# A change to a kernel

A Trainium2 kernel in raw Bass. Each change is traced through the code before it is run; then its result is given, and at the end why.

## The inputs

From the reference program:

~~~python
kernel_name = 'mk_gnn_ffn_d2_gnn_r8_1ed52c'
~~~

The reference program's inputs, by name, type and shape:

~~~text
x: float32 [6250, 256]
src: int32 [106250]
dst: int32 [106250]
edge_weight: float32 [106250]
L0_gnn_W6: float32 [256, 256]
L0_gnn_b6: float32 [256]
L0_gnn_W7: float32 [256, 256]
L0_gnn_b7: float32 [256]
L0_gnn_Wp: float32 [256, 256]
L0_gnn_bp: float32 [256]
L0_ffn_Wr: float32 [256, 8]
L0_ffn_br: float32 [8]
L0_ffn_W1: float32 [8, 256, 512]
L0_ffn_b1: float32 [8, 512]
L0_ffn_W2: float32 [8, 512, 256]
L0_ffn_b2: float32 [8, 256]
L0_ffn_gamma: float32 [256]
L0_ffn_beta: float32 [256]
L1_gnn_W1: float32 [256, 256]
L1_gnn_b1: float32 [256]
L1_gnn_W2: float32 [256, 256]
L1_gnn_b2: float32 [256]
L1_ffn_gate_w: float32 [256, 8]
L1_ffn_gate_b: float32 [8]
L1_ffn_w1: float32 [8, 256, 1024]
L1_ffn_b1: float32 [8, 1024]
L1_ffn_w2: float32 [8, 1024, 256]
L1_ffn_b2: float32 [8, 256]
~~~

## The kernel

This version passes the check below. Parts that the changes do not touch are left out, as marked.

~~~python
import concourse.bass as bass
from concourse import mybir
from contextlib import ExitStack
N = 6250
D = 256
NE = 106250
P = 128
NT = -(-N // P)
# ... lines 9 to 16 stand in the diff
ROW1 = D + 4
Q = 4
RS_ = 8
PX = (NT - 1) * D // (Q * ROW1)
ROUND = RS_ + PX
PXT = -(-PX * Q * ROW1 // D)
NB = -(-NE // (P * P))
# ... lines 24 to 30 stand in the diff
HIGH = NP // LOW
NPW = NP + W
# ... lines 33 to 36 left out
assert FIRST + LAP * NI + 4 + U <= NBT
NG = -(-NE // (P * P)) * P // Q
BK = 4
EC = NB * P
E0, F0 = 8, 512
E1, F1 = 8, 1024
# ... lines 43 to 52 stand in the diff
KS = 18
SL = KS * P
# ... lines 55 to 58 left out
UNITS = -(-NLT // 2)
PARTED = KS // 4 + 1
RK = 4
C3 = 3
NGK = 124
# ... lines 64 to 93 left out
class Count:
    def __init__(self, sem, base=0):
        self.sem, self.base, self.k, self.i, self.per = sem, base, 0, None, 0
# ... lines 97 to 111 left out
def gnn_ffn(nc, x, src, dst, edge_weight, W6, b6, W7, b7, Wp, bp, Wr, br, W1a, b1a, W2a, b2a, gamma, beta,
            G1, g1, G2, g2, gate_w, gate_b, w1, b1, w2, b2, out):
    f32, i32, u32, i16, bf16 = (mybir.dt.float32, mybir.dt.int32, mybir.dt.uint32, mybir.dt.int16, mybir.dt.bfloat16)
    ALU, ACT, AX, ENG = mybir.AluOpType, mybir.ActivationFunctionType, mybir.AxisListType, mybir.EngineType
    def ts(t, w):
        return bass.ds(t * w, w)
    def a_node(t):
        return t.with_bounds(min_val=0, max_val=N)
    tab1 = nc.dram_tensor("tab1", [NP, ROW1], f32).ap()
# ... lines 121 to 128 stand in the diff
    tab1_v = tab1.rearrange("(h l) d -> l h d", l=LOW)
    ctx = ExitStack()
    with ctx:
        def sb(name, shape, dt=f32):
            return ctx.enter_context(nc.sbuf_tensor(name, shape, dt))
        def sem(name):
            return ctx.enter_context(nc.semaphore(name))
        X = sb("X", [P, NT * D])
        ACC = sb("ACC", [P, (NT + 1) * D])
        WORK = sb("WORK", [P, 14912])
        SRC = sb("SRC", [P, EC], i32)
        DST = sb("DST", [P, EC])
        HSB = sb("HSB", [P, 8 * D])
        EW, NRM, BC = HSB[:, 0:EC], HSB[:, EC:2 * EC], HSB[:, 2 * EC:2 * EC + D]
        assert 2 * EC + D == 8 * D and KS == 18
        XIN = sb("XIN", [P, U * D])
# ... lines 145 to 152 left out
        TRI = sb("TRI", [P, P])
# ... lines 154 to 157 left out
        IDX = sb("IDX", [P, Q], i32)
        IOTA = sb("IOTA", [P, P], i16)
        VALID = sb("VALID", [P, NT])
        MV = sb("MV", [P, NT * 2])
        RS = sb("RS", [P, NT])
# ... lines 163 to 166 left out
        R7 = sb("R7", [P, U])
# ... lines 168 to 175 stand in the diff
        PRD = sb("PRD", [P, 4 * Q])
# ... lines 177 to 180 left out
        NMR = sb("NMR", [P, NT])
# ... lines 182 to 191 left out
        OPR = CNT
# ... lines 193 to 199 stand in the diff
        B1L = sb("B1L", [P, E1 * FC1])
        PSA = ctx.enter_context(nc.psum_tensor("PSA", [P, 8 * 512], f32))
        PS = [PSA[:, b * 512:(b + 1) * 512] for b in range(8)]
# ... lines 203 to 250 left out
        RSL, NEG = WORK[:, 13952:13953], WORK[:, 13953:13954]
# ... lines 252 to 293 left out
        LOH = [[WORK[:, o + k * P:o + (k + 1) * P].bitcast(bf16) for k in range(2)] for o in (D2, D3)]
        UNH = [[WORK[:, o + D + k * D:o + D + (k + 1) * D].bitcast(bf16) for k in range(2)] for o in (D2, D3)]
# ... lines 296 to 321 left out
        H1 = WORK[:, 0:FC1 * CAP]
        XT1 = WORK[:, 7824:7824 + KC * CAP]
        YS = WORK[:, 9780:9780 + 2 * RB * D]
        W1L = ACC[:, 0:2 * KC * F1]
        W2L = ACC[:, 4096:4096 + 2 * FC1 * D]
        RBF = ACC[:, 8192:8192 + 2 * RB * ROW1]
# ... lines 328 to 338 stand in the diff
        OH = WORK[:, GY:GY + NY]
        RESET = [WORK[:, GY + NY + k * 128:GY + NY + (k + 1) * 128] for k in range(2)]
        LG = WORK[:, GY + NY + 256:GY + NY + 256 + NT * EM]
        GZ = GY + NY + 256 + NT * EM
# ... lines 343 to 351 stand in the diff
        s_meta, s_metad, s_metal = sem("chunk_ends_ready"), sem("chunk_ends_stored"), sem("chunk_ends_loaded")
# ... lines 353 to 360 left out
        s_din, s_dibd = sem("incoming_degrees_ready"), sem("degrees_spread")
# ... lines 362 to 368 stand in the diff
        s_xin, s_xtp, s_xt = sem("tile_in"), sem("tile_transposed"), sem("transposed_tile_copied")
# ... lines 370 to 373 left out
        s_row = [sem(f"rows_gathered_{q}") for q in range(RS_)]
        s_rx = [sem(f"first_rows_or_token_rows_gathered_{q}") for q in range(PX)]
# ... lines 376 to 388 left out
        s_tt, s_ft = sem("sums_transposed"), sem("transposed_sums_copied")
# ... lines 390 to 393 left out
        s_v7, s_d7 = sem("variances_of_7"), sem("deviations_of_7")
# ... lines 395 to 411 stand in the diff
        block = ctx.enter_context(nc.Block())
# ... lines 413 to 419 stand in the diff
            n = BEGIN[layer] + g
# ... lines 421 to 423 left out
        TURNS = turn_of(1, NGR - 1) + 1
# ... lines 425 to 434 left out
        def wait_rows(engine, layer, g):
            if in_x(layer, g):
                engine.wait_ge(s_rx[slot_of(layer, g)], 16 * Q * (g // ROUND + 1))
            elif layer >= 2:
                k, q = late_turn(layer, g)
# ... lines 440 to 445 stand in the diff
            return v.rearrange("p (t e) -> p t e", e=E1)
        def by_block(v):
            return v.rearrange("p (c n) -> p c n", c=KC)
        def window_count(engine, g):
            return nc.values_load_multi_w_load_instructions(
                EXTRA[0:1, bass.ds(g, 1)], engines=(engine,), min_val=0, max_val=NP // W,
# ... lines 452 to 488 left out
        def group_of(i):
            return [i0 <= i < i1 for i0, i1 in GROUPS].index(True)
# ... lines 491 to 512 left out
        def _(sp):
# ... lines 514 to 578 left out
            for sb_t, dr in ((BA, b6), (BC, bp), (GAM, gamma), (BET, beta)):
                sp.dma_start(sb_t[:, :], dr.rearrange("(a d) -> a d", a=1).to_broadcast([P, D])).then_inc(s_par, 16)
            sp.dma_start(GBS[:, :], gate_b.rearrange("(a d) -> a d", a=1).to_broadcast([P, E1])).then_inc(s_par, 16)
            sp.dma_start(WRS[:, :].rearrange("p (k e) -> p k e", k=KC),
                         Wr.rearrange("(k p) e -> p k e", p=P)).then_inc(s_par, 16)
            sp.dma_start(GWS[:, :].rearrange("p (k e) -> p k e", k=KC)[:, :, 0:E1],
                         gate_w.rearrange("(k p) e -> p k e", p=P)).then_inc(s_par, 16)
            sp.dma_start(SM[0:1, 8:8 + E0], br.rearrange("(a e) -> a e", a=1)).then_inc(s_par, 16)
            with nc.allow_non_contiguous_dma(reason="256 elements, once"):
                sp.dma_start(B7C[:, :], b7.rearrange("(c p) -> p c", p=P)).then_inc(s_par, 16)
            store_table(TAB1, tab1)
# ... lines 590 to 599 stand in the diff
                        .then_inc(s_b1, 16)
            sp.wait_ge(s_din, 1)
            sp.dma_start(degrees_d, DEGROW[:, 0:NP]).then_inc(s_cst, 16)
            sp.wait_ge(s_cst, 16)
            sp.dma_start(DIB[:, 0:NP], degrees_d[0:1, :].to_broadcast([P, NP])).then_inc(s_dibd, 16)
# ... lines 605 to 620 left out
            with sp.If(window_count(ENG.SP, NG + 1) > 0):
# ... lines 622 to 625 left out
                sp.dma_start(X[0:LAST, full * D:NT * D], x[full * P:N, :]).then_inc(s_rs, 16)
# ... lines 627 to 631 left out
            for k, e in enumerate(chosen):
                sp.dma_start(W1S[:, k * KC * F0:(k + 1) * KC * F0].rearrange("p (k f) -> p k f", k=KC),
                             W1a[bass.ds(e, 1), :, :].rearrange("e (k p) f -> p (e k) f", p=P)).then_inc(s_fw, 16)
# ... lines 635 to 637 left out
            for k, e in enumerate(chosen):
                sp.dma_start(W2S[:, k * FC0 * D:(k + 1) * FC0 * D].rearrange("p (k f) -> p k f", k=FC0),
                             W2a[bass.ds(e, 1), :, :].rearrange("e (k p) f -> p (e k) f", p=P)).then_inc(s_fl, 16)
                sp.dma_start(B2P[:, k * D:(k + 1) * D], b2a[bass.ds(e, 1), :].to_broadcast([P, D])).then_inc(s_fl, 16)
# ... lines 642 to 650 left out
            for sb_t, dr in ((BA, g1), (BB, g2)):
                sp.dma_start(sb_t[:, :], dr.rearrange("(a d) -> a d", a=1).to_broadcast([P, D])).then_inc(s_w, 16)
# ... lines 653 to 667 left out
            def load_expert(e):
                k = e % 2
                sp.dma_start(W1L[:, k * KC * F1:(k + 1) * KC * F1].rearrange("p (k f) -> p k f", k=KC),
                             w1[e].rearrange("(k p) f -> p k f", p=P)).then_inc(s_lw[k], 16)
# ... lines 672 to 713 stand in the diff
            po.iota(BOUND.bitcast(i32), pattern=[[242, NGR]], base=-7 * 242, channel_multiplier=0).then_inc(s_const, 1)
            def gather_edges(layer, tab, width):
                for g in range(GROUPS_OF[layer]):
                    m = turn_of(layer, g)
                    if layer == 2 and g < RK:
                        po.wait_ge(s_free, 4 + BEGIN[2])
                    elif layer >= 2:
                        po.wait_ge(s_p, BEGIN[layer] + g - RK + 1)
# ... lines 722 to 729 left out
                    for k, rows in enumerate(rows_of(layer, g)):
                        c = Q * g + k
                        po.indirect_dma_start(
                            out=rows[:, 0:width], out_offset=None, in_=tab[:, :],
                            in_offset=bass.IndirectOffsetOnAxis(ap=SRC[:, c:c + 1].bitcast(u32), axis=0))\
# ... lines 735 to 740 left out
            def gather_wide(tab, width):
                with po.If(window_count(ENG.Pool, NG) > 0):
                    with po.Fori(0, NGR) as g:
                        with po.If(window_count(ENG.Pool, g) > 0):
                            hold(s_ri, po.snap(turn))
                            for k in range(Q):
                                po.indirect_dma_start(
                                    out=ROWS[k][:, 0:width], out_offset=None, in_=tab[:, :],
                                    in_offset=bass.IndirectOffsetOnAxis(ap=IDX[:, k:k + 1].bitcast(u32), axis=0))\
# ... lines 750 to 755 left out
            po.memset(DEGROW, 0.0).then_inc(s_accz, 1)
# ... lines 757 to 767 left out
            po.wait_ge(s_dost, 16)
# ... lines 769 to 777 left out
            gather_edges(2, tab3, D)
# ... lines 779 to 818 stand in the diff
        def _(pe):
            pe.wait_ge(s_const, 14)
# ... lines 821 to 978 left out
            def count_unit(layer, n):
# ... lines 980 to 983 left out
                low, units = LOH[i][n % 2], UNH[i][n % 2]
# ... lines 985 to 1162 left out
            sum_edges(3)
            def positions(j):
# ... lines 1165 to 1170 stand in the diff
                    .then_inc(s_cum, 1)
            def turn_sums(t):
                if t >= BK:
                    pe.wait_ge(s_ft, NT * 3 + t - BK + 1)
# ... lines 1175 to 1180 stand in the diff
            for t in range(NT):
                if t + BK - 1 < NT:
# ... lines 1183 to 1188 left out
                                     start=(c == 0), stop=(c == KC - 1))
                last.then_inc(s_u6, 1)
# ... lines 1191 to 1212 stand in the diff
                    if q >= 4:
# ... lines 1214 to 1221 left out
                for r in range(RB):
# ... lines 1223 to 1225 left out
                    if e or r >= BK:
                        pe.wait_ge(s_1y, RB * e + r - BK + 1)
                    for f in range(FC1):
                        if not r and f == FC1 - 1:
                            pe.wait_ge(s_1h, NU1 * (e + 1) - 1)
                        last = pe.matmul(PS[BK + r % BK][0:rows, 0:D],
                                         H1[:, f * CAP + r * P:f * CAP + r * P + rows],
# ... lines 1233 to 1240 stand in the diff
        @block.scalar
        def _(ac):
# ... lines 1243 to 1248 left out
            ac.dma_start(X[0:LAST, full * D:NT * D], x[full * P:N, :]).then_inc(s_x, 16)
            ac.wait_ge(s_const, 14)
            def deviation_of_batch(i, n):
                ac.wait_ge(s_vb, NI * n + i + 1)
                ac.activation(SD[:, U * i:U * (i + 1)].rearrange("p (t a) -> p t a", a=1),
                              MV[:, 2 * U * i:2 * U * (i + 1)].rearrange("p (t c) -> p t c", c=2)[:, :, 1:2],
                              ACT.Sqrt, bias=EPSL[:, :]).then_inc(s_sb, 1)
            def normalise_first(t):
                if t >= 2 * U and t % U == 0:
                    ac.wait_ge(s_stg, t - U)
                ac.activation(stage(t), X[:, t * D:(t + 1) * D], ACT.Identity, bias=NMR[:, t:t + 1],
                              scale=RS[:, t:t + 1]).then_inc(s_put, 1)
# ... lines 1261 to 1265 left out
            ac.activation(weight_columns[:, :, 1:2], ONE[:, 0:1].rearrange("p (c a) -> p c a", a=1)
                          .to_broadcast([P, NC, 1]), ACT.Copy).then_inc(s_ewo, 1)
            for b in range(NBT):
# ... lines 1269 to 1271 left out
                for j in range(HB - PB):
                    k, c = b % 2 * HB + j, HB * b + j
                    last = ac.activation(LOWW[:, k * LOW:(k + 1) * LOW], LO[:, k * LOW:(k + 1) * LOW], ACT.Copy,
                                         scale=EW[:, c:c + 1])
# ... lines 1276 to 1468 left out
            def copy_last(t):
                if t >= BK:
                    ac.wait_ge(s_u6, t - BK + 1)
                ac.wait_ge(s_tt, NT * 3 + t + 1)
                ac.activation(FT[t % BK], slot_f(t), ACT.Copy).then_inc(s_ft, 1)
            def square(t):
                ac.wait_ge(s_a6, t + 1)
                if t >= 2:
                    ac.wait_ge(s_vb, NI * 3 + t - 1)
                ac.activation(SQD[t % 2], X[:, t * D:(t + 1) * D], ACT.Square, bias=LG[:, t * EM + E1:(t + 1) * EM],
                              accum_out=SSQ[:, t:t + 1]).then_inc(s_vb, 1)
                if t % U == U - 1:
                    i = t // U
# ... lines 1482 to 1495 stand in the diff
                ac.activation(TA[:, a:b], TA[:, a:b], ACT.Exp).then_inc(s_eo, 1)
            for g in range(NGK):
# ... lines 1498 to 1500 left out
                for k in gates_of(g):
                    n, turn = divmod(k, 3)
                    if turn == 1 and n < NT + KC:
                        ac.wait_ge(s_lt, n + 1)
                        if n >= 2:
                            ac.wait_ge(s_gate, n - 1)
                        ac.activation(XG[n % 2], slot_n(n), ACT.Copy).then_inc(s_lc, 1)
            ac.wait_ge(s_gate, NT + KC + 1)
            ac.activation(LG, PS[6][:, 0:NT * EM], ACT.Copy).then_inc(s_lc, 1)
            for c in range(KC):
                ac.activation(WG[:, c * DG + D:(c + 1) * DG], slot_g(NT + c), ACT.Copy).then_inc(s_lc, 1)
            ac.activation(GSUM[:, :], slot_g(NT + KC), ACT.Copy).then_inc(s_lc, 1)
            for t in range(BK - 1):
                copy_last(t)
            for t in range(NT):
# ... lines 1516 to 1518 left out
                    square(t - 1)
# ... lines 1520 to 1532 stand in the diff
                    if e and r == 0:
                        ac.wait_ge(s_1u, NU1 * e)
                    rows = min(P, CAP - r * P)
# ... lines 1536 to 1541 stand in the diff
                    ac.wait_ge(s_b1, 16 * E1)
                for q in range(NU1):
                    f, h0, hn = q // 2, (q % 2) * HALF, (HALF, CAP - HALF)[q % 2]
                    ac.wait_ge(s_1u, NU1 * e + q + 1)
# ... lines 1546 to 1551 stand in the diff
                ve.wait_ge(s_dv, dve.now())
# ... lines 1553 to 1570 left out
            ve.memset(E_SRC[:, (NB - 1) * P:NB * P], N - 1).then_inc(s_pad, 1)
            ve.memset(E_DST[:, (NB - 1) * P:NB * P], N).then_inc(s_pad, 1)
# ... lines 1573 to 1836 left out
            def wide_group(layer, g, whole):
                extra = window_count(ENG.DVE, g)
                with ve.If(extra > 0):
                    base = a_node(first_node(g))
# ... lines 1841 to 1845 left out
                    up, low = nc.values_load_multi_w_load_instructions(
# ... lines 1847 to 2044 left out
            def wide_degrees():
                with ve.If(window_count(ENG.DVE, NG) > 0):
                    with ve.Fori(0, NGR) as g:
                        extra = window_count(ENG.DVE, g)
                        with ve.If(extra > 0):
                            base = a_node(first_node(g))
# ... lines 2051 to 2122 left out
            def add_to_mean(t):
                scale = RSL if t == NT - 1 else RS[:, t:t + 1]
# ... lines 2125 to 2437 left out
            def list_first():
                lists = by_pair(PAIRS_S)[:, 0:2 * UNITS, :]
                nodes, codes = EW[:, 0:2 * UNITS], EW[:, 2 * UNITS:4 * UNITS]
                whole, places = (NRM[:, k * UNITS:(k + 2) * UNITS].bitcast(i32) for k in (0, 2))
# ... lines 2442 to 2601 left out
            def stage_third(i):
                tk = slice(U * i, U * (i + 1))
# ... lines 2604 to 2677 left out
            def prepare_gating(g):
# ... lines 2679 to 2686 left out
                ve.wait_ge(s_nid, 2)
# ... lines 2688 to 2693 left out
                for k in range(2):
                    ends = RESET[k][:, 0:E1 * (U * (k + 1) + 1)].rearrange("p (e s) -> p s e", e=E1)[:, 0:1, :]
# ... lines 2696 to 2703 stand in the diff
            def by_tile(v, t0, t1):
                return v[:, t0 * E1:t1 * E1].rearrange("p (t e) -> p t e", e=E1)
            def by_logit(t0, t1):
                return LG[:, t0 * EM:t1 * EM].rearrange("p (t e) -> p t e", e=EM)
            def spread(v, t0, t1):
                return v[:, t0:t1].rearrange("p (t a) -> p t a", a=1).to_broadcast([P, t1 - t0, E1])
            def choose(j):
                t0, t1 = (U * i for i in GROUPS[j])
                ve.wait_ge(s_n6, GROUPS[j][1])
# ... lines 2713 to 2724 left out
                ve.tensor_tensor(ta, lg, spread(MX, t0, t1), ALU.subtract).then_inc(s_ei, 1)
# ... lines 2726 to 2735 left out
                if t1 == NT:
                    step(ve.tensor_tensor(oh, oh, spread(VALID, t0, t1), ALU.mult))
                    settle()
                ve.tensor_tensor_scan(counts_of(CUM, j), RESET[(t1 - t0) // U - 1][:, 0:E1 * (t1 - t0 + 1)],
# ... lines 2740 to 2747 stand in the diff
                ve.tensor_tensor(counts_of(CU, j), gate_of(j)[:, 256:256 + E1 * (t1 - t0 + 1)],
                                 counts_of(OH, j), ALU.mult).then_inc(s_pos, 1)
                settle()
                if t1 < NT:
                    ve.tensor_copy(ends_of(OH, j + 1, 0), ends_of(CUM, j, t1 - t0))
                step(ve.reciprocal(PRB[:, tk], SE[:, tk]))
# ... lines 2754 to 2774 stand in the diff
                step(ve.reciprocal(RS[:, tk], SD[:, tk]))
# ... lines 2776 to 2789 stand in the diff
                if not t:
                    ve.wait_ge(s_lc, NT + KC + 4)
                x_t, lg_t = X[:, t * D:(t + 1) * D], LG[:, t * EM:(t + 1) * EM]
                step(ve.scalar_tensor_tensor(lg_t, slot_6(t)[:, D:DG], DINV[:, t:t + 1], lg_t, ALU.mult, ALU.add))
                ve.scalar_tensor_tensor(x_t, slot_6(t)[:, 0:D], DINV[:, t:t + 1], x_t, ALU.mult, ALU.add)\
# ... lines 2795 to 2836 stand in the diff
                    step(ve.tensor_scalar(YM[0:rows], v, 0.0, 0.0, ALU.mult, ALU.is_equal))
                    settle()
                    step(ve.tensor_tensor(c, c, o, ALU.mult))
# ... lines 2840 to 2847 stand in the diff
        'L1_ffn_w2', 'L1_ffn_b2']
# ... lines 2849 to 2863 left out
~~~

## The check

Each version is built for the chip and then run in the instruction-level simulator with its race detector on. The run must end, and the outputs must be finite and agree with the reference within bounds. A version can fail by a data race, a semaphore race, a deadlock, NaN or inf, wrong values, a read of memory that it has not written, or a refusal by the build. The simulator fills memory that was never written with NaN and refuses most reads of bytes that still belong to an earlier tile.

## Change 1, to the kernel above

~~~diff
--- before.py
+++ after.py
@@ -9,8 +9,6 @@
 NP = NT * P
 LAST = N - (NT - 1) * P
 U = 7
-VR = 4
-RL = 4 * U
 GROUPS = ((0, 2), (2, 4), (4, 5), (5, 6), (6, 7))
 NI = NT // U
 KC = D // P
@@ -24,7 +22,6 @@
 NC = -(-(-(-NE // P)) // 16) * 16
 NGR = NC // Q
 AHEAD = 4
-BEHIND = 5
 UP, DOWN = 2, 4
 W = 64
 LOW = 64
@@ -43,10 +40,9 @@
 FC0, FC1 = F0 // P, F1 // P
 CAP = -(-(5 * N) // (4 * E1))
 RB = -(-CAP // P)
-LASTR = CAP - (RB - 1) * P
 HALF = (CAP + 1) // 2
-DUMP = E1 * CAP
-CLEAR = -(-DUMP // (16 * P))
+BLOCKS = E1 * RB
+AT_ONCE = 2 * RB
 GT = U * P
 EM = E1 + 1
 DG = D + EM
@@ -121,8 +117,7 @@
     tab2 = nc.dram_tensor("tab2", [NP, D], f32).ap()
     tab3 = nc.dram_tensor("tab3", [NP, D], f32).ap()
     tab4 = nc.dram_tensor("tab4", [NP, D], f32).ap()
-    slots_x = nc.dram_tensor("slots_x", [DUMP + NP, ROW1], f32).ap()
-    before_y = nc.dram_tensor("before_y", [NP, D], f32).ap()
+    before_y = nc.dram_tensor("before_y", [NP, ROW1], f32).ap()
     meta_d = nc.dram_tensor("meta_d", [2, EC], f32).ap()
     degrees_d = nc.dram_tensor("degrees_d", [3, NP], f32).ap()
     ends_d = nc.dram_tensor("ends_d", [P, NC], f32).ap()
@@ -168,8 +163,7 @@
         NR7 = sb("NR7", [P, U])
         SSQ = sb("SSQ", [P, NT])
         NRV = sb("NRV", [P, NT])
-        IDS = sb("IDS", [P, NT], i32)
-        IDB = sb("IDB", [P, 2 * RB], i32)
+        IDB = sb("IDB", [P, BLOCKS], i32)
         DIE = sb("DIE", [P, 4 * Q])
         DIX = sb("DIX", [P, Q])
         DRX = sb("DRX", [P, Q])
@@ -193,7 +187,7 @@
         LOOPS = sb("LOOPS", [P, NT])
         OFFW = sb("OFFW", [P, 1])
         THR = sb("THR", [P, 1])
-        FILL = sb("FILL", [P, ROW1])
+        FILL = sb("FILL", [P, P])
         GBS = sb("GBS", [P, E1])
         GSUM = sb("GSUM", [P, EM])
         B1S = sb("B1S", [P, 2 * FC0])
@@ -328,11 +322,10 @@
         B2L = [GAM, BET]
         YV, YC, YE = ([XT[:, (3 * k + n) * D:(3 * k + n + 1) * D] for k in range(2)] for n in range(3))
         YM = XT[:, 6 * D:7 * D].bitcast(i32)
-        WGT = MV[:, 0:2 * RB]
         NX = NT * E1
         G0 = 8960 + BK * D
         PA, E8, E8I = (WORK[:, G0 + k * NX:G0 + (k + 1) * NX] for k in range(3))
-        MX, SE, PRB, IXF, POS, KEP, SLT, DMP, NIDI, NID, DMN = (
+        MX, SE, PRB, IXF, POS, KEP, SLT, SLH, NIDI, NID, SLL = (
             WORK[:, G0 + 3 * NX + k * 64:G0 + 3 * NX + k * 64 + NT] for k in range(11))
         NY = E1 * (NT + len(GROUPS))
         GY = G0 + 3 * NX + 11 * 64
@@ -343,9 +336,13 @@
         TA, CU, CUM = (WORK[:, GZ + o:GZ + o + n] for o, n in ((0, NX), (NX, NY), (NX + NY, NY)))
         SQD = [WORK[:, GZ + NX + 2 * NY + k * D:GZ + NX + 2 * NY + (k + 1) * D] for k in range(2)]
         assert GZ <= 13120 and GZ + NX + 2 * NY + 2 * D <= 14912
-        RING = [WORK[:, u * ROW1:(u + 1) * ROW1] for u in range(RL)]
-        RINGS = WORK[:, 0:RL * ROW1].rearrange("p (u d) -> p u d", d=ROW1)
-        assert RL * ROW1 <= 8960
+        SLOT_LOW = [WORK[:, k * 2 * U * P:(k + 1) * 2 * U * P] for k in range(2)]
+        SLOT_NODE = [WORK[:, (4 * U + k * U) * P:(4 * U + (k + 1) * U) * P] for k in range(2)]
+        NUMBERS = WORK[:, 6 * U * P:6 * U * P + P]
+        NODES, NONE = (WORK[:, 6 * U * P + P + k * BLOCKS:6 * U * P + P + (k + 1) * BLOCKS] for k in range(2))
+        SCALES = WORK[:, 6 * U * P + P + 2 * BLOCKS:6 * U * P + P + 2 * BLOCKS + 3 * NT]
+        SLI = [WORK[:, 6144 + k * 64:6144 + k * 64 + NT].bitcast(i32) for k in range(3)]
+        assert 2 * BLOCKS == P and 6 * U * P + P + 2 * BLOCKS + 3 * NT <= 6144
         s_pad, s_const = sem("pads_set"), sem("constants_ready")
         s_x, s_e, s_w, s_par = sem("x_loaded"), sem("edges_loaded"), sem("weights_loaded"), sem("parameters_loaded")
         s_ef, s_et, s_es = sem("edges_as_floats"), sem("edges_transposed"), sem("edge_columns_ready")
@@ -362,7 +359,7 @@
         s_cst, s_cld = sem("counts_stored"), sem("count_columns_loaded")
         s_ewo, s_nmx = sem("weights_and_ones"), sem("negative_means_ready")
         s_hg, s_slo = sem("weighted_onehots_from_gpsimd"), sem("low_parts_ready")
-        s_dost, s_accz, s_zf = sem("degree_column_stored"), sem("sums_cleared"), sem("slots_cleared")
+        s_dost, s_accz = sem("degree_column_stored"), sem("sums_cleared")
         s_sz = sem("first_sums_cleared")
         s_vb, s_sb = sem("variances_of_batch"), sem("deviations_of_batch")
         s_run, s_tot = sem("running_sums_ready"), sem("totals_and_route_logits")
@@ -395,17 +392,17 @@
         s_sq, s_nr = sem("squares_ready"), sem("lengths_ready")
         s_gate, s_pos = sem("rows_times_gate"), sem("positions_read")
         s_n6 = sem("last_scales")
-        s_nrm, s_lt, s_lc = sem("rows_normalised"), sem("old_rows_transposed"), sem("old_rows_copied")
+        s_z, s_lt, s_lc = sem("block_normalised"), sem("old_rows_transposed"), sem("old_rows_copied")
         s_b1 = sem("second_biases_loaded")
         s_nid = sem("numbers_ready")
         s_ei, s_eo = sem("gate_exp_input"), sem("gate_exp_done")
-        s_oh, s_cum, s_ix = sem("choices_ready"), sem("positions_summed"), sem("slots_known")
-        s_sct = [sem(f"batches_scattered_{k}") for k in range(RL // U)]
+        s_oh, s_cum, s_hot = sem("choices_ready"), sem("positions_summed"), sem("slot_onehots_ready")
+        s_idp, s_ida, s_xe = sem("slots_filled"), sem("slot_nodes_added"), sem("node_scales_ready")
         s_lw = [sem(f"expert_loaded_{k}") for k in range(2)]
         s_1t, s_1x, s_1u = sem("rows_transposed"), sem("rows_copied"), sem("up1_product")
         s_1h, s_1d, s_1y = sem("hidden1_ready"), sem("down1_product"), sem("y_taken")
         s_ys = [sem(f"blocks_scattered_{k}") for k in range(2)]
-        s_xg, ALL_RX = s_rx[0:U], 16 * Q * 2
+        s_xg = s_rx[0:RB] + s_row
         s_idb, s_sum, s_out, s_by = sem("tokens_known"), sem("block_final"), sem("out_stored"), sem("rows_stored")
         s_dv = sem("vector_steps")
         dve = Count(s_dv)
@@ -413,7 +410,6 @@
         TAB1, TAB2, TAB3, TAB4 = range(4)
         NU = 2 * FC0 * 2
         NU1 = FC1 * 2
-        PARTS = ((0, RB - 1, P), (RB - 1, RB, LASTR))
         def in_x(layer, g):
             return layer == 0 and g < 2 * ROUND and g % ROUND >= RS_
         def turn_of(layer, g):
@@ -440,6 +436,16 @@
                 engine.wait_ge(s_row[q], 16 * Q * (len(range(q, TURNS, RS_)) + k + 1))
             else:
                 engine.wait_ge(s_row[slot_of(layer, g)], 16 * Q * (turn_of(layer, g) // RS_ + 1))
+        def rows_of_block(n):
+            return min(P, CAP - n % RB * P)
+        def block_of(n):
+            k = n % AT_ONCE
+            return RBF[0:rows_of_block(n), k * ROW1:(k + 1) * ROW1]
+        def block_landed(engine, n):
+            k, before = n % AT_ONCE, 2
+            if k >= RB:
+                before = len(range(k - RB, TURNS, RS_)) + (len(range(k - RB, 2 * NGK, RK)) if k - RB < RK else 0)
+            engine.wait_ge(s_xg[k], 16 * Q * before + 16 * (n // AT_ONCE + 1))
         def per_tile(v, width):
             return v.rearrange("p (t a) -> p t a", a=1).to_broadcast([P, NT, width])
         def by_expert(v):
@@ -590,10 +596,6 @@
             sp.wait_ge(s_deg, 1)
             sp.dma_start(tab1_v[:, :, D:ROW1], DOX[:, :].rearrange("p (h c) -> p h c", c=4)).then_inc(s_dost, 16)
             sp.dma_start(ends_d, DST[:, 0:NC]).then_inc(s_metad, 16)
-            sp.wait_ge(s_const, 14)
-            for k in range(CLEAR):
-                sp.dma_start(slots_x[k * 16 * P:(k + 1) * 16 * P, :].rearrange("(t p) d -> p t d", p=P),
-                             FILL[:, :].rearrange("p (a d) -> p a d", a=1).to_broadcast([P, 16, ROW1])).then_inc(s_zf, 16)
             with nc.allow_non_contiguous_dma(reason="8192 elements, once"):
                 for e in range(E1):
                     sp.dma_start(B1L[:, e * FC1:(e + 1) * FC1], b1[e].rearrange("(f p) -> p f", p=P))\
@@ -672,42 +674,44 @@
                 sp.dma_start(W2L[:, k * FC1 * D:(k + 1) * FC1 * D].rearrange("p (k f) -> p k f", k=FC1),
                              w2[e].rearrange("(k p) f -> p k f", p=P)).then_inc(s_lw[k], 16)
                 sp.dma_start(B2L[k][:, :], b2[e:e + 1, :].to_broadcast([P, D])).then_inc(s_lw[k], 16)
+            def store_scales(j):
+                t0, t1 = (U * i for i in GROUPS[j])
+                sp.wait_ge(s_xe, j + 1)
+                with nc.allow_non_contiguous_dma(reason="three scalars of each node, once"):
+                    sp.dma_start(before_y[t0 * P:t1 * P, D:D + 3].rearrange("(t p) c -> p t c", p=P),
+                                 SCALES[:, 3 * t0:3 * t1].rearrange("p (t c) -> p t c", c=3)).then_inc(s_by, 16)
             for i in range(NI):
                 sp.wait_ge(s_a6, U * (i + 1))
                 r0, r1 = U * i, min(U * (i + 1), full)
-                sp.dma_start(before_y[U * i * P:U * (i + 1) * P, :].rearrange("(t p) d -> p t d", p=P),
+                sp.dma_start(before_y[U * i * P:U * (i + 1) * P, 0:D].rearrange("(t p) d -> p t d", p=P),
                              X[:, U * i * D:U * (i + 1) * D].rearrange("p (t d) -> p t d", d=D)).then_inc(s_by, 16)
                 sp.dma_start(out[r0 * P:r1 * P, :].rearrange("(t p) d -> p t d", p=P),
                              X[:, r0 * D:r1 * D].rearrange("p (t d) -> p t d", d=D)).then_inc(s_out, 16)
+                for j, (i0, i1) in enumerate(GROUPS):
+                    if i == i1:
+                        store_scales(j)
             sp.dma_start(out[full * P:N, :], X[0:LAST, full * D:NT * D]).then_inc(s_out, 16)
             sp.wait_ge(s_tt, 4 * NT)
             load_expert(0)
-            for k in range(RL // U):
-                sp.wait_ge(s_sct[k], 16 * U * len(range(k, NI, RL // U)))
+            store_scales(len(GROUPS) - 1)
             for e in range(E1):
                 k = e % 2
                 if e >= 2:
                     sp.wait_ge(s_1y, RB * (e - 1))
                 if e:
                     load_expert(e)
-                for r0, r1, rows in PARTS:
-                    sp.dma_start(RBF[0:rows, (k * RB + r0) * ROW1:(k * RB + r1) * ROW1]
-                                 .rearrange("p (r d) -> p r d", d=ROW1),
-                                 slots_x[e * CAP + r0 * P:e * CAP + (r1 - 1) * P + rows, :]
-                                 .rearrange("(r p) d -> p r d", p=rows)).then_inc(s_lw[k], 16)
         @block.gpsimd
         def _(po):
             for tile, value in ((IDN, 0.0), (ONE, 1.0), (EPSL, EPS_LN), (EPSD, EPS_DEG), (ZERO, 0.0), (VALID, 1.0)):
                 po.memset(tile[:, :], value).then_inc(s_const, 1)
-            po.memset(FILL[:, 0:D], 0.0).then_inc(s_const, 1)
-            po.memset(FILL[:, D:ROW1], float(N)).then_inc(s_const, 1)
+            po.memset(FILL[:, :], 0.0).then_inc(s_const, 2)
             po.memset(DIB_END, 0.0).then_inc(s_const, 1)
             po.memset(GWS[:, :].rearrange("p (k e) -> p k e", k=KC)[:, :, E1:EM], -1.0 / D).then_inc(s_const, 1)
             po.iota(IOTA[:, :], pattern=[[1, P]], base=0, channel_multiplier=0).then_inc(s_const, 1)
             po.wait_ge(s_const, 11)
             po.affine_select(out=IDN[:, :], in_=IDN[:, :], compare_op=ALU.not_equal, fill=1.0, base=0,
                              pattern=[[-1, P]], channel_multiplier=1).then_inc(s_const, 1)
-            po.affine_select(out=TRI[:, :], in_=FILL[:, 0:P], compare_op=ALU.is_ge, fill=-1.0, base=0,
+            po.affine_select(out=TRI[:, :], in_=FILL[:, :], compare_op=ALU.is_ge, fill=-1.0, base=0,
                              pattern=[[1, P]], channel_multiplier=-1).then_inc(s_const, 1)
             po.affine_select(out=VALID[:, NT - 1:NT], in_=VALID[:, NT - 1:NT], compare_op=ALU.is_ge, fill=0.0,
                              base=LAST - 1, pattern=[[0, 1]], channel_multiplier=-1).then_inc(s_const, 1)
@@ -779,40 +783,30 @@
             gather_wide(tab3, D)
             table_stored(TAB4)
             po.wait_ge(s_sums, 3)
-            po.iota(NIDI.bitcast(i32), pattern=[[P, NT]], base=0, channel_multiplier=1).then_inc(s_nid, 1)
+            po.iota(NIDI.bitcast(i32), pattern=[[P, NT]], base=1, channel_multiplier=1).then_inc(s_nid, 1)
             po.iota(E8I.bitcast(i32), pattern=[[0, NT], [1, E1]], base=0, channel_multiplier=0).then_inc(s_nid, 1)
             gather_edges(3, tab4, D)
             gather_wide(tab4, D)
-            po.wait_ge(s_zf, 16 * CLEAR)
-            for t in range(NT):
-                po.wait_ge(s_ix, group_of(t // U) + 1)
-                if t % U >= VR:
-                    po.wait_ge(s_nrm, (U - VR) * (t // U) + t % U - VR + 1)
-                po.indirect_dma_start(
-                    out=slots_x[:, :], out_offset=bass.IndirectOffsetOnAxis(ap=IDS[:, t:t + 1].bitcast(u32), axis=0),
-                    in_=RING[t % RL], in_offset=None).then_inc(s_sct[t % RL // U], 16)
-            def tokens(n):
-                rows = min(P, CAP - n % RB * P)
-                col = n // RB % 2 * RB + n % RB
-                return rows, bass.IndirectOffsetOnAxis(ap=IDB[0:rows, col:col + 1].bitcast(u32), axis=0)
-            po.wait_ge(s_by, 16 * NI)
+            def nodes_of(n):
+                return bass.IndirectOffsetOnAxis(ap=IDB[0:rows_of_block(n), n:n + 1].bitcast(u32), axis=0)
+            def gather_block(n):
+                po.indirect_dma_start(out=block_of(n), out_offset=None, in_=before_y[:, :], in_offset=nodes_of(n))\
+                    .then_inc(s_xg[n % AT_ONCE], 16)
+            po.wait_ge(s_tt, 4 * NT)
+            po.wait_ge(s_by, 16 * (NI + len(GROUPS)))
+            po.wait_ge(s_idb, 1)
+            for n in range(AT_ONCE):
+                gather_block(n)
             po.wait_ge(s_out, 16 * (NI + 1))
-            for n in range(E1 * RB + BEHIND):
-                if n < E1 * RB:
-                    rows, which = tokens(n)
-                    po.wait_ge(s_idb, n // RB + 1)
-                    if n >= U:
-                        po.wait_ge(s_sum, n - U + 1)
-                    po.indirect_dma_start(out=XIN[0:rows, n % U * D:(n % U + 1) * D], out_offset=None,
-                                          in_=before_y[:, :], in_offset=which).then_inc(s_xg[n % U], 16)
-                if n >= BEHIND:
-                    m = n - BEHIND
-                    rows, which = tokens(m)
-                    col = m // RB % 2 * RB + m % RB
-                    po.wait_ge(s_sum, m + 1)
-                    po.indirect_dma_start(out=out[:, :], out_offset=which, in_=YS[0:rows, col * D:(col + 1) * D],
-                                          in_offset=None, bounds_check=N - 1, oob_is_err=False)\
-                        .then_inc(s_ys[m // RB % 2], 16)
+            for n in range(BLOCKS):
+                col = n % AT_ONCE
+                po.wait_ge(s_sum, n + 1)
+                po.indirect_dma_start(out=out[:, :], out_offset=nodes_of(n),
+                                      in_=YS[0:rows_of_block(n), col * D:(col + 1) * D],
+                                      in_offset=None, bounds_check=N - 1, oob_is_err=False)\
+                    .then_inc(s_ys[n // RB % 2], 16)
+                if n + AT_ONCE < BLOCKS:
+                    gather_block(n + AT_ONCE)
             for k in range(2):
                 po.wait_ge(s_ys[k], 16 * RB * (E1 // 2))
         @block.tensor
@@ -1165,6 +1159,7 @@
                 a, b = 0, E1 * (U * (GROUPS[j][1] - GROUPS[j][0]) + 1)
                 if j:
                     pe.wait_ge(s_pos, j)
+                    pe.wait_ge(s_ida, j)
                 pe.wait_ge(s_oh, j + 1)
                 pe.matmul(gate_of(j)[:, 256:256 + b - a], TRI[:, :], counts_of(OH, j), start=True, stop=False)
                 pe.matmul(gate_of(j)[:, 256:256 + b - a], ONE[:, :], counts_of(CUM, j), start=False, stop=True)\
@@ -1175,6 +1170,15 @@
                 for c in range(KC):
                     last = pe.transpose(slot_f(t)[:, c * P:(c + 1) * P], sums(t)[:, c * P:(c + 1) * P], IDN[:, :])
                 last.then_inc(s_tt, 1)
+            def fill_slots(j):
+                pe.wait_ge(s_hot, j + 1)
+                if j:
+                    pe.wait_ge(s_ida, j)
+                n = U * (GROUPS[j][1] - GROUPS[j][0])
+                for u in range(n):
+                    last = pe.matmul(PS[3][:, 0:BLOCKS], SLOT_LOW[j % 2][:, u * P:(u + 1) * P],
+                                     SLOT_NODE[j % 2][:, u * BLOCKS:(u + 1) * BLOCKS], start=(u == 0), stop=(u == n - 1))
+                last.then_inc(s_idp, 1)
             pe.wait_ge(s_lc, NT + KC + 4)
             for t in range(BK - 1):
                 turn_sums(t)
@@ -1191,22 +1195,28 @@
                 for j, (i0, i1) in enumerate(GROUPS):
                     if t == U * i1 + 4:
                         positions(j)
+                    if t == U * i1 + 9:
+                        fill_slots(j)
+            fill_slots(len(GROUPS) - 2)
             positions(len(GROUPS) - 1)
+            fill_slots(len(GROUPS) - 1)
             pe.wait_ge(s_a6, NT)
             def turn_block(e, r):
-                k, rows = e % 2, min(P, CAP - r * P)
+                n = RB * e + r
+                rows, z = rows_of_block(n), n % U * D
+                pe.wait_ge(s_z, n + 1)
                 if r >= BK:
-                    pe.wait_ge(s_1x, RB * e + r - BK + 1)
+                    pe.wait_ge(s_1x, n - BK + 1)
                 for c in range(KC):
                     last = pe.transpose(PS[r % BK][:, c * P:c * P + rows],
-                                        RBF[0:rows, (k * RB + r) * ROW1 + c * P:(k * RB + r) * ROW1 + (c + 1) * P],
+                                        XIN[0:rows, z + c * P:z + (c + 1) * P],
                                         IDN[0:rows, 0:rows])
                 last.then_inc(s_1t, 1)
-            pe.wait_ge(s_lw[0], 80)
             for r in range(RB):
                 turn_block(0, r)
             for e in range(E1):
                 k = e % 2
+                pe.wait_ge(s_lw[k], 48 * (e // 2 + 1))
                 pe.wait_ge(s_1x, RB * (e + 1))
                 for q in range(NU1):
                     f, h0, hn = q // 2, (q % 2) * HALF, (HALF, CAP - HALF)[q % 2]
@@ -1233,8 +1243,6 @@
                                          W2L[:, (k * FC1 + f) * D:(k * FC1 + f + 1) * D],
                                          start=(f == 0), stop=(f == FC1 - 1))
                     last.then_inc(s_1d, 1)
-                    if not r and e + 1 < E1:
-                        pe.wait_ge(s_lw[1 - k], 80 * ((e + 1) // 2 + 1))
                     for v in range(r + 1 if r else 0, min(r + 2, RB)):
                         if e + 1 < E1:
                             turn_block(e + 1, v)
@@ -1482,14 +1490,6 @@
                     ac.wait_ge(s_vb, NI * 3 + t + 1)
                     ac.activation(SD[:, U * i:U * (i + 1)], SSQ[:, U * i:U * (i + 1)], ACT.Sqrt, bias=EPSL[:, :],
                                   scale=1.0 / D).then_inc(s_sb, 1)
-            def normalise(t):
-                i, u = divmod(t, U)
-                if u == VR:
-                    ac.wait_ge(s_n6, i + 1)
-                    if U * i >= RL:
-                        ac.wait_ge(s_sct[U * i % RL // U], 16 * U * (U * i // RL))
-                ac.activation(RING[t % RL][:, 0:D], X[:, t * D:(t + 1) * D], ACT.Identity, bias=NMR[:, t:t + 1],
-                              scale=RS[:, t:t + 1]).then_inc(s_nrm, 1)
             def exponents(j):
                 a, b = U * GROUPS[j][0] * E1, U * GROUPS[j][1] * E1
                 ac.wait_ge(s_ei, j + 1)
@@ -1520,13 +1520,17 @@
                 for j, (i0, i1) in enumerate(GROUPS):
                     if t == U * i1 + 3:
                         exponents(j)
-                if t >= U:
-                    for u in ((), (), (), (4,), (5,), (6,), ())[t % U]:
-                        normalise(t // U * U - U + u)
             square(NT - 1)
-            for t in range(NT - U + VR, NT):
-                normalise(t)
             exponents(len(GROUPS) - 1)
+            def normalise_block(n):
+                block_landed(ac, n)
+                if n >= U:
+                    ac.wait_ge(s_1t, n - U + 1)
+                block = block_of(n)
+                ac.activation(XIN[0:rows_of_block(n), n % U * D:(n % U + 1) * D], block[:, 0:D], ACT.Identity,
+                              bias=block[:, D + 1:D + 2], scale=block[:, D:D + 1]).then_inc(s_z, 1)
+            for n in range(BK):
+                normalise_block(n)
             for e in range(E1):
                 for r in range(RB):
                     ac.wait_ge(s_1t, RB * e + r + 1)
@@ -1536,6 +1540,8 @@
                     ac.activation(by_block(XT1)[:, :, r * P:r * P + rows],
                                   by_block(PS[r % BK][:, 0:D])[:, :, 0:rows], ACT.Copy)\
                         .then_inc(s_1x, 1)
+                    if r + BK < RB:
+                        normalise_block(RB * e + r + BK)
                 if e:
                     ac.wait_ge(s_1d, RB * e)
                 else:
@@ -1546,6 +1552,8 @@
                     ac.activation(H1[:, f * CAP + h0:f * CAP + h0 + hn],
                                   PS[q % 4][:, 0:hn], ACT.Relu, bias=B1L[:, e * FC1 + f:e * FC1 + f + 1])\
                         .then_inc(s_1h, 1)
+                    if e + 1 < E1 and q % 4 == 3:
+                        normalise_block(RB * (e + 1) + q // 4)
         @block.vector
         def _(ve):
             def settle():
@@ -2696,8 +2704,6 @@
                     step(ve.memset(ends, 0.0))
                 settle()
                 step(ve.tensor_scalar(PA, E8, -1.0, float(E1), ALU.mult, ALU.add))
-                step(ve.tensor_scalar(DMP, NID, float(DUMP), None, ALU.add))
-                step(ve.tensor_scalar(DMN, NID, float(DUMP + 1), None, ALU.add))
                 settle()
             sum_edges(3, prepare_gating)
             ve.wait_ge(s_xb, NT)
@@ -2740,8 +2746,10 @@
                                       counts_of(OH, j), 0.0, ALU.mult, ALU.add).then_inc(s_oh, 1)
             def place_tokens(j):
                 t0, t1 = (U * i for i in GROUPS[j])
-                u0 = t0 % RL
-                tk = slice(t0, t1)
+                n, tk = t1 - t0, slice(t0, t1)
+                whole, high, low = (v[:, tk] for v in SLI)
+                low_of, node_of = (v[j % 2][:, 0:n * w].rearrange("p (t m) -> p t m", m=w)
+                                   for v, w in ((SLOT_LOW, P), (SLOT_NODE, BLOCKS)))
                 ve.wait_ge(s_eo, j + 1)
                 step(ve.tensor_reduce(SE[:, tk], by_tile(TA, t0, t1), AX.X, ALU.add))
                 ve.wait_ge(s_cum, j + 1)
@@ -2754,21 +2762,42 @@
                 ve.wait_ge(s_pos, j + 1)
                 step(ve.tensor_reduce(POS[:, tk], chosen_of(CU, j), AX.X, ALU.add))
                 settle()
+                step(ve.tensor_scalar(SLT[:, tk], POS[:, tk], -1.0, None, ALU.add))
                 step(ve.tensor_scalar(KEP[:, tk], POS[:, tk], float(CAP), None, ALU.is_le))
-                step(ve.scalar_tensor_tensor(SLT[:, tk], IXF[:, tk], float(CAP), POS[:, tk], ALU.mult, ALU.add))
-                ve.tensor_copy(RINGS[:, u0:u0 + t1 - t0, D:D + 1], NID[:, tk].rearrange("p (t a) -> p t a", a=1))
-                step(ve.tensor_copy(RINGS[:, u0:u0 + t1 - t0, D + 1:D + 2],
-                                    PRB[:, tk].rearrange("p (t a) -> p t a", a=1)))
-                settle()
+                scales_3 = SCALES.rearrange("p (t c) -> p t c", c=3)
+                for c, v in enumerate((RS, NMR, PRB)):
+                    last = ve.tensor_copy(scales_3[:, t0:t1, c:c + 1], v[:, tk].rearrange("p (t a) -> p t a", a=1))
+                last.then_inc(s_xe, 1)
+                settle()
+                step(ve.tensor_copy(whole, SLT[:, tk]))
+                step(ve.tensor_tensor(KEP[:, tk], KEP[:, tk], NID[:, tk], ALU.mult))
+                settle()
+                step(ve.tensor_scalar(low, whole, P - 1, None, ALU.bitwise_and))
+                step(ve.tensor_scalar(high, whole, 7, None, ALU.arith_shift_right))
                 if t1 == NT:
                     step(ve.tensor_tensor(KEP[:, tk], KEP[:, tk], VALID[:, tk], ALU.mult))
-                step(ve.tensor_tensor(SLT[:, tk], SLT[:, tk], DMN[:, tk], ALU.subtract))
-                settle()
-                step(ve.tensor_tensor(SLT[:, tk], SLT[:, tk], KEP[:, tk], ALU.mult))
-                settle()
-                step(ve.tensor_tensor(SLT[:, tk], SLT[:, tk], DMP[:, tk], ALU.add))
-                settle()
-                ve.tensor_copy(IDS[:, tk], SLT[:, tk]).then_inc(s_ix, 1)
+                settle()
+                step(ve.tensor_copy(SLL[:, tk], low))
+                step(ve.tensor_copy(SLH[:, tk], high))
+                settle()
+                step(ve.scalar_tensor_tensor(SLH[:, tk], IXF[:, tk], float(RB), SLH[:, tk], ALU.mult, ALU.add))
+                if j >= 2:
+                    ve.wait_ge(s_idp, j - 1)
+                def against(count, numbers):
+                    return (NUMBERS[:, 0:count].rearrange("p (a m) -> p a m", a=1).to_broadcast([P, n, count]),
+                            numbers[:, tk].rearrange("p (t a) -> p t a", a=1).to_broadcast([P, n, count]))
+                step(ve.tensor_tensor(low_of, *against(P, SLL), ALU.is_equal))
+                settle()
+                step(ve.tensor_tensor(node_of, *against(BLOCKS, SLH), ALU.is_equal))
+                settle()
+                ve.tensor_tensor(node_of, node_of, against(BLOCKS, KEP)[1], ALU.mult).then_inc(s_hot, 1)
+            def take_nodes(j):
+                ve.wait_ge(s_idp, j + 1)
+                if j:
+                    ve.wait_ge(s_ida, j)
+                    ve.tensor_tensor(NODES, NODES, PS[3][:, 0:BLOCKS], ALU.add).then_inc(s_ida, 1)
+                else:
+                    ve.tensor_copy(NODES, PS[3][:, 0:BLOCKS]).then_inc(s_ida, 1)
             def scales(i):
                 tk = slice(U * i, U * (i + 1))
                 ve.wait_ge(s_sb, 3 * NI + i + 1)
@@ -2776,14 +2805,8 @@
                 settle()
                 ve.tensor_tensor(NMR[:, tk].rearrange("p (t a) -> p t a", a=1), by_logit(U * i, U * (i + 1))[:, :, E1:EM],
                                  RS[:, tk].rearrange("p (t a) -> p t a", a=1), ALU.mult).then_inc(s_n6, 1)
-            def normalise(t):
-                i, u = divmod(t, U)
-                if not u:
-                    ve.wait_ge(s_n6, i + 1)
-                    if U * i >= RL:
-                        ve.wait_ge(s_sct[U * i % RL // U], 16 * U * (U * i // RL))
-                step(ve.tensor_scalar(RING[t % RL][:, 0:D], X[:, t * D:(t + 1) * D], RS[:, t:t + 1], NMR[:, t:t + 1],
-                                      ALU.mult, ALU.add))
+            step(ve.tensor_copy(NUMBERS, IOTA[:, :]))
+            settle()
             for t in range(NT):
                 i, u = divmod(t, U)
                 ve.wait_ge(s_u6, t + 1)
@@ -2795,42 +2818,38 @@
                     .then_inc(s_a6, 1)
                 if u == 2 and i:
                     scales(i - 1)
-                if i and u in (3, 4):
-                    for v in (2 * u - 6, 2 * u - 5):
-                        normalise(U * (i - 1) + v)
                 for j, (i0, i1) in enumerate(GROUPS):
                     if t == U * i1 + 2:
                         choose(j)
                     if t == U * i1 + 5:
                         place_tokens(j)
+                    if t == U * i1 + 10:
+                        take_nodes(j)
+            take_nodes(len(GROUPS) - 2)
             scales(NI - 1)
             choose(len(GROUPS) - 1)
-            for t in range(NT - U, NT - U + VR):
-                normalise(t)
             place_tokens(len(GROUPS) - 1)
-            def tokens_of(e):
+            take_nodes(len(GROUPS) - 1)
+            ve.wait_ge(s_ida, len(GROUPS))
+            step(ve.tensor_scalar(NONE, NODES, 0.0, float(N + 1), ALU.is_equal, ALU.mult))
+            settle()
+            step(ve.scalar_tensor_tensor(NODES, NODES, -1.0, NONE, ALU.add, ALU.add))
+            settle()
+            ve.tensor_copy(IDB[:, :], NODES).then_inc(s_idb, 1)
+            for e in range(E1):
                 k = e % 2
-                ve.wait_ge(s_lw[k], 80 * (e // 2 + 1))
+                ve.wait_ge(s_lw[k], 48 * (e // 2 + 1))
                 if e >= 2:
                     ve.wait_ge(s_ys[k], 16 * RB * (e // 2))
-                blocks = RBF[:, k * RB * ROW1:(k + 1) * RB * ROW1].rearrange("p (r d) -> p r d", d=ROW1)
-                for into, c in ((IDB, D), (WGT, D + 1)):
-                    col = into[:, k * RB:(k + 1) * RB].rearrange("p (r a) -> p r a", a=1)
-                    for r0, r1, rows in PARTS:
-                        last = ve.tensor_copy(col[0:rows, r0:r1, :], blocks[0:rows, r0:r1, c:c + 1])
-                last.then_inc(s_idb, 1)
-            for e in range(E1):
-                k = e % 2
-                tokens_of(e)
                 for r in range(RB):
                     n = e * RB + r
-                    rows, col = min(P, CAP - r * P), k * RB + r
+                    rows, col, block = rows_of_block(n), k * RB + r, block_of(n)
                     y, v, c, o = (a[0:rows] for a in (YS[:, col * D:(col + 1) * D], YV[n % 2], YC[n % 2], YE[n % 2]))
                     ve.wait_ge(s_1d, n + 1)
                     ve.tensor_tensor(y, PS[BK + r % BK][0:rows, 0:D], B2L[k][0:rows, :], ALU.add).then_inc(s_1y, 1)
-                    ve.wait_ge(s_idb, e + 1)
+                    block_landed(ve, n)
                     ve.wait_ge(s_1y, n + 1)
-                    step(ve.tensor_scalar(v, y, WGT[0:rows, col:col + 1], None, ALU.mult))
+                    step(ve.tensor_scalar(v, y, block[:, D + 2:D + 3], None, ALU.mult))
                     settle()
                     ve.tensor_scalar(c, v, -1e4, 1e4, ALU.max, ALU.min)
                     ve.tensor_tensor(o, v, v, ALU.is_equal)
@@ -2840,8 +2859,7 @@
                     settle()
                     step(ve.copy_predicated(c, YM[0:rows], v))
                     settle()
-                    ve.wait_ge(s_xg[n % U], ALL_RX + 16 * (n // U + 1))
-                    ve.tensor_tensor(y, XIN[0:rows, n % U * D:(n % U + 1) * D], c, ALU.add).then_inc(s_sum, 1)
+                    ve.tensor_tensor(y, block[:, 0:D], c, ALU.add).then_inc(s_sum, 1)
 _INS = ['x', 'src', 'dst', 'edge_weight', 'L0_gnn_W6', 'L0_gnn_b6', 'L0_gnn_W7', 'L0_gnn_b7', 'L0_gnn_Wp', 'L0_gnn_bp',
         'L0_ffn_Wr', 'L0_ffn_br', 'L0_ffn_W1', 'L0_ffn_b1', 'L0_ffn_W2', 'L0_ffn_b2', 'L0_ffn_gamma', 'L0_ffn_beta',
         'L1_gnn_W1', 'L1_gnn_b1', 'L1_gnn_W2', 'L1_gnn_b2', 'L1_ffn_gate_w', 'L1_ffn_gate_b', 'L1_ffn_w1', 'L1_ffn_b1',
~~~

### Trace

1. The diff, in its order.
- Constants: VR, RL, BEHIND, LASTR, DUMP and CLEAR go; BLOCKS=64 and AT_ONCE=16 come (CAP=977, RB=8).
- DRAM: `slots_x` goes; `before_y` becomes [6272, 260].
- SBUF: IDS goes, IDB becomes [P, 64], FILL becomes [P, 128], WGT and RING go.
- WORK views: SLOT_LOW, SLOT_NODE, NUMBERS, NODES, NONE, SCALES, SLI; DMP and DMN become SLH and SLL.
- Semaphores: s_zf, s_nrm, s_ix and s_sct go; s_z, s_hot, s_idp, s_ida and s_xe come; s_xg is now 8 of s_rx plus 8 of s_row.
- SP: no clearing, scale columns stored, no block loads. Pool: FILL memset increments by 2, `base=1` iota, gathers of blocks, scatters.
- PE: `fill_slots` in PS[3], `turn_block` reads XIN. ACT: `normalise_block`. DVE: slot one-hots, `take_nodes`, block columns as weights.

2. WORK layout. SLOT_LOW is 0..3584 (2 × 1792 = 14 tiles × 128), SLOT_NODE 3584..5376 (2 × 896 = 14 × 64), NUMBERS 5376..5504, NODES and NONE to 5632, SCALES to 5779, SLI 6144..6321. Nothing overlaps and both assertions hold. Later H1 covers 0..7816. Does H1 overwrite SCALES under its DMA? ACT writes H1 only after blocks landed, Pool gathers after `s_by` reaches 16*12, and the scale stores count in that. NODES is safe through `s_idb` in the same chain.

3. Constants semaphore. Six memsets, FILL with 2, DIB_END, GWS and IOTA make 11, and three selects make 14, so `wait_ge(s_const, 11)` and the 14s hold. TRI reads FILL's full 128 columns, all zero.

4. Slot arithmetic. TRI is -1 where p > j, so POS is a 1-based position. POS=1 gives SLT=0, low 0, high 0. POS=977 gives 976: high 7, low 80, the last of 81 rows. A dropped token has KEP=0 and contributes 0. A padded node has POS=0, SLT=-1, but VALID zeroes KEP. NID is node+1 from `base=1`. An empty slot sums to 0, so NONE=6251 and the index is 0-1+6251=6250=N. That is a real row of `before_y`, and the scatter's `bounds_check=N - 1` drops it. Filled slots give node. The matmul adds one nonzero product per cell, an integer below 6273.

5. DVE hazards in `place_tokens`. Each dependent read follows a `settle()`: SLT before `whole`, `whole` before low and high, SLL and SLH before the next. Of SLL and SLH, the `low_of` compare reads only SLL, already settled; the next settle covers SLH and `low_of`. RS and NMR were waited through s_n6 in `choose`; PRB is settled. KEP is settled before the final multiply. The instruction's DVE operands include at most one PSUM tensor, in `take_nodes`.

6. Slot buffer reuse: group j waits `s_idp >= j - 1`, so fill j-2 has finished with buffer j%2. For j=2 that is 1, fill 0; for j=4 it is 3, fill 2.

7. Schedule of bank 3. PE: positions at t=18, 32, 39, 46 and after the loop; fills at 23, 37, 44, then two after the loop. DVE: places at 19, 33, 40, 47, end; takes at 24, 38, 45, end, end. Could positions(2) at PE t=39 deadlock on s_ida=2? Take 1 is at DVE t=38, which needs s_u6=39 and s_idp=2, both already issued by PE. `choose(2)` at DVE t=37 needs s_n6=5, from ACT's square of tile 34, which needs no PE tile past 39. Positions(3) at 46 needs take 2 at 45. After the loop, fill(3), take(3), choose(4), positions(4), place(4), fill(4), take(4) follow in one chain. No cycle.

8. Does PE write bank 3 while DVE reads it? Fill j waits s_hot, which follows DVE's gate read and, for j>0, s_ida=j; positions j waits s_ida=j. Each closes its own side. Whether slot_f or slot_6 also lie in bank 3 stands in lines left out.

9. SP stores. Group 0 is stored at i=2 after s_a6=21, place at 19; group 1 at i=4, 35 against 33; group 2 at i=5, 42 against 40; group 3 at i=6, 49 against 47; group 4 explicitly last. 7 + 5 = 12 increments match Pool's wait.

10. Column 259. The stores write columns 0..255 and 256..258; the gather reads all 260. Column D+3 is never written, so NaN bytes travel into RBF. Who computes on them? ACT reads 0:D, D and D+1; DVE reads D+2 and 0:D. Nothing reads D+3, so the NaN reaches no arithmetic and no output. A copy alone remains the exposure.

11. Landing counts. For k<8, s_rx had two rounds of four gathers, 128; PX=11 gives every slot two rounds, as the removed ALL_RX had. For k≥8, s_row's base uses TURNS as `wait_rows` does, plus 62 rounds for q<4. That rests on both late layers having NGK=124 groups; GROUPS_OF is left out, but ACT's layer-3 loop prints `range(NGK)`.

12. Expert pipeline. ACT normalises 0..3, then 4..7 behind copies 0..3; PE's turn 4 needs s_z=5 and s_1x=1, both given. Block 7 waits s_1t=1 before reusing XIN slot 0. In expert 0's hidden loop, q=3, 7, 11, 15 normalise 8..11; block 11 waits s_1t=5. PE turns blocks 8..11 with the first down products, and 12..15 follow ACT's next copies. Block 16 needs gather 16, after s_sum=1, from s_1d=1 in expert 0: earlier work. Last: blocks 56..59 come in e=6 and 60..63 in e=7, gathered after s_sum 41..48, expert 5. No circular wait.

13. RBF reuse. Gather n+16 waits s_sum n+1; DVE's last read of block n increments that, and ACT's read precedes it through s_z, s_1t, s_1x, s_1d. RBF lies in ACC 8192..12352, free after the waited s_tt=4*NT. Weights: three loads give 48, matching PE and DVE.

14. PS[3] in `turn_block(e+1, 3)`: s_z for it follows ACT's q=15 read in ACT's queue, which the Trainium skill's PSUM page calls strict FIFO, so bank 3 is free.

15. NUMBERS is written earlier than the old ring ever was, right after `sum_edges(3)` and the s_xb wait. Whether XG or a unit one-hot still occupies 5376..5504 stands in left-out lines; printed lines show no conflict.

16. No printed line leads to a failure. The riskiest new access is the gathered block with its unwritten fourth column, closed by consumers stopping at D+2. The next is the early NUMBERS write. The forecast is a pass, with doubt for those unseen places.

Verdict before the run: it passes the check (chance of passing: 64 in 100).

### Result

The version produced NaN or inf.

~~~text
NonfiniteError: before_y has 128 nan elements, 0.38461538461538464% of the runs that the gather moves
~~~

## Trying a fix

Step 10 found the unwritten column 259 but dismissed it: each gathered row of `before_y` carries one NaN, 128 in 128 × 260 elements, the printed 0.3846%. The gather itself is checked. The rows must end at D+3, which needs no filler value and no more of WORK.

~~~diff
--- before.py
+++ after.py
@@ -118,5 +118,5 @@
     tab3 = nc.dram_tensor("tab3", [NP, D], f32).ap()
     tab4 = nc.dram_tensor("tab4", [NP, D], f32).ap()
-    before_y = nc.dram_tensor("before_y", [NP, ROW1], f32).ap()
+    before_y = nc.dram_tensor("before_y", [NP, D + 3], f32).ap()
     meta_d = nc.dram_tensor("meta_d", [2, EC], f32).ap()
     degrees_d = nc.dram_tensor("degrees_d", [3, NP], f32).ap()
@@ -441,5 +441,5 @@
         def block_of(n):
             k = n % AT_ONCE
-            return RBF[0:rows_of_block(n), k * ROW1:(k + 1) * ROW1]
+            return RBF[0:rows_of_block(n), k * ROW1:k * ROW1 + D + 3]
         def block_landed(engine, n):
             k, before = n % AT_ONCE, 2
~~~

The stores write columns 0..255 and 256..258 of all 49 tiles, so every element of a 259-wide row is written before the gather. Source and destination widths agree, and ACT and DVE read no column past D+2. The block pitch in RBF stays ROW1, and no semaphore count changes. The new risk is small, an odd row length. The larger one is a second fault behind the gather, in the expert pipeline or the early NUMBERS write. Chance of passing: 77 in 100.

The patched version passed the check.

The pass confirms that a 259-wide row is fully written and that its odd length builds; the patched version was not run on a chip. The patch cures the unwritten read, adds no order and gives up nothing of the change. The cause's "The rows must end at D+3" is too strong: storing a value in column 259 would also complete the row. Neither hunk was run alone.

## Why change 1 failed

The deciding rule is the check's: memory never written holds NaN, and an indirect gather that moves it fails. The message shows that the elements moved by a gather are inspected, whether or not anyone later computes with them.

In the passing kernel `before_y` was `[NP, D]` and fully stored. `slots_x` was `ROW1` wide, and every slot row that was later loaded from it was first cleared from `FILL`, whose columns `D:ROW1` held `float(N)`.

On a chip (not run) the code shows no harm: ACT reads `0:D`, `D`, `D + 1`; DVE reads `D + 2` and `0:D`. The stale cell is only moved.

The trace in hindsight. Step 10 stated the facts, and its "the NaN reaches no arithmetic and no output" is true of the printed consumers. It went wrong in treating that as enough, which assumes that the check looks only at operands of arithmetic and at outputs. A gather is itself a read.

Comparing the store's `D:D + 3` with `in_=before_y[:, :]` and `[NP, ROW1]` decided the case before the run. Step 16 then ranked this access as the riskiest and closed it with the same argument about consumers. Its "No printed line leads to a failure" is false: the row width, the stores and the gather are all printed.

Steps 2, 3, 9 and 13 hold on the printed code in their WORK offsets, the 14 of `s_const`, the 12 increments of `s_by` and the 48 per expert load. The patched version's pass showed no second fault.

To carry over. When a change widens a DRAM row that a DMA, such as an indirect gather, moves whole, count the columns every store writes against the full row width. Under this check an unwritten column fails at the read that moves it, here the gather, even if no engine ever computes with it.
